# Rescheduling the FFN block's attention value sums: column halves interleaved with the score matmuls on the tensor engine

A Trainium2 kernel in raw Bass, reviewed for correctness before it was run.

## The reference

~~~python
import numpy as np
import jax
import jax.numpy as jnp
def _softmax(x, axis=-1):
    return jax.nn.softmax(x, axis=axis)
def _gelu(x):
    return jax.nn.gelu(x, approximate=True)
def _silu(x):
    return jax.nn.silu(x)
def _sigmoid(x):
    return jax.nn.sigmoid(x)
def _layernorm(x, axis=-1, eps=1e-05):
    m = jnp.mean(x, axis=axis, keepdims=True)
    v = jnp.var(x, axis=axis, keepdims=True)
    return (x - m) / jnp.sqrt(v + eps)
def _scatter_add(tgt, idx, src, axis=0):
    return tgt.at[idx].add(src)
def _segment_sum(src, seg, n):
    return jax.ops.segment_sum(src, seg, n)
kernel_name = 'mk_decoder_preln_d1_seqx_r8_030039'
def setup_inputs(seed: int=0):
    np.random.seed(seed)
    _w = jnp.asarray
    def _rec_inputs():
        import jax
        import jax.numpy as jnp
        _rk = jax.random.key(seed)
        x = -0.0002928 + 1 * jax.random.normal(jax.random.fold_in(_rk, 1), (4, 512, 128), jnp.float32)
        _lenS = 512 - jax.random.randint(jax.random.fold_in(_rk, 7), (4,), 0, max(1, 512 // 4) + 1, jnp.int32)
        _lenS2 = 154 - jax.random.randint(jax.random.fold_in(_rk, 8), (4,), 0, max(1, 154 // 4) + 1, jnp.int32)
        _ctx_1024P = jax.random.normal(jax.random.fold_in(_rk, 11), (4, 16, 128), jnp.float32)
        _ctx_1024c = jax.random.dirichlet(jax.random.fold_in(_rk, 511), 0.3 * jnp.ones((16,), jnp.float32), (4, 154))
        _ctx_1024t = jnp.einsum('bsk,bkd->bsd', _ctx_1024c, _ctx_1024P)
        _ctx_1024t = _ctx_1024t * jax.lax.rsqrt(jnp.mean(jnp.square(_ctx_1024t)) + 1e-12) * 0.953939
        ctx_1024 = -1.39393e-06 + 0.999914 * (_ctx_1024t + 0.3 * jax.random.normal(jax.random.fold_in(_rk, 611), (4, 154, 128), jnp.float32))
        _validS = jnp.arange(512)[None, :] < _lenS[:, None]
        _validS2 = jnp.arange(154)[None, :] < _lenS2[:, None]
        _causal = jnp.tril(jnp.ones((512, 512), dtype=bool))
        mask_Bx1xSxS2_ik1 = jnp.where(jnp.broadcast_to(_validS2[:, None, None, :], (4, 1, 512, 154)), 1, 0).astype(jnp.int32)
        return (x, ctx_1024, mask_Bx1xSxS2_ik1)
    x, ctx_1024, mask_Bx1xSxS2_ik1 = _rec_inputs()
    def _L0_attn_setup():
        import jax, jax.numpy as jnp
        import numpy as np
        D = 128
        key = jax.random.key(seed)
        k0, k1, k2, k3 = jax.random.split(key, 4)
        x = jax.random.normal(k0, (4, 256, D), dtype=jnp.float32)
        Wk = jax.random.normal(k1, (D, D), dtype=jnp.float32) * 0.02
        Wq = jax.random.normal(k2, (D, D), dtype=jnp.float32) * 0.02
        Wv = jax.random.normal(k3, (D, D), dtype=jnp.float32) * 0.02
        return {'x': x, 'Wk': Wk, 'Wq': Wq, 'Wv': Wv}
    _L0_attn_all = _L0_attn_setup()
    _L0_attn_in = {k: v for k, v in _L0_attn_all.items() if k in ('Wk', 'Wq', 'Wv')}
    del _L0_attn_all
    def _L0_xattn_setup():
        import jax, jax.numpy as jnp
        import numpy as np
        D_MODEL = 128
        NUM_HEAD = 16
        D_K = D_MODEL // NUM_HEAD
        def _split_heads(x):
            b, s, _ = x.shape
            return x.reshape(b, s, NUM_HEAD, D_K).transpose(0, 2, 1, 3)
        key = jax.random.key(seed)
        ks = jax.random.split(key, 13)
        B, S = (2, 256)
        s = 1.0 / np.sqrt(D_MODEL)
        return {'q': jax.random.normal(ks[0], (B, S, D_MODEL), jnp.float32), 'k': jax.random.normal(ks[1], (B, S, D_MODEL), jnp.float32), 'v': jax.random.normal(ks[2], (B, S, D_MODEL), jnp.float32), 'mask': jax.random.randint(ks[3], (B, 1, S, S), 0, 2, jnp.int32), 'wq': jax.random.normal(ks[4], (D_MODEL, D_MODEL), jnp.float32) * s, 'bq': jax.random.normal(ks[5], (D_MODEL,), jnp.float32) * 0.02, 'wk': jax.random.normal(ks[6], (D_MODEL, D_MODEL), jnp.float32) * s, 'bk': jax.random.normal(ks[7], (D_MODEL,), jnp.float32) * 0.02, 'wv': jax.random.normal(ks[8], (D_MODEL, D_MODEL), jnp.float32) * s, 'bv': jax.random.normal(ks[9], (D_MODEL,), jnp.float32) * 0.02, 'wo': jax.random.normal(ks[10], (D_MODEL, D_MODEL), jnp.float32) * s, 'bo': jax.random.normal(ks[11], (D_MODEL,), jnp.float32) * 0.02}
    _L0_xattn_all = _L0_xattn_setup()
    _L0_xattn_in = {k: v for k, v in _L0_xattn_all.items() if k in ('wq', 'bq', 'wk', 'bk', 'wv', 'bv', 'wo', 'bo')}
    del _L0_xattn_all
    def _L0_ffn_setup():
        import jax, jax.numpy as jnp
        import numpy as np
        from math import sqrt
        B, S, D, H, E, K, FF = (2, 128, 128, 16, 8, 2, 512)
        HD = D // H
        EPS = 1e-05
        def _rope_cache(seq_len, hd):
            inv_freq = 1.0 / 10000.0 ** (jnp.arange(0, hd, 2, dtype=jnp.float32) / hd)
            t = jnp.arange(seq_len, dtype=jnp.float32)
            freqs = t[:, None] * inv_freq[None, :]
            emb = jnp.concatenate([freqs, freqs], axis=-1)
            return (jnp.cos(emb), jnp.sin(emb))
        def _rotate_half(x):
            x1, x2 = jnp.split(x, 2, axis=-1)
            return jnp.concatenate([-x2, x1], axis=-1)
        def _layernorm(x, g, b):
            m = jnp.mean(x, axis=-1, keepdims=True)
            v = jnp.var(x, axis=-1, keepdims=True)
            return (x - m) * jax.lax.rsqrt(v + EPS) * g + b
        def _forward(x, Wq, bq, Wk, bk, Wv, bv, Wo, bo, Wg, bg, W1, b1, W2, b2, g1, be1, g2, be2):
            bsz, seq, d = x.shape
            q = (x @ Wq + bq).reshape(bsz, seq, H, HD).transpose(0, 2, 1, 3)
            k = (x @ Wk + bk).reshape(bsz, seq, H, HD).transpose(0, 2, 1, 3)
            v = (x @ Wv + bv).reshape(bsz, seq, H, HD).transpose(0, 2, 1, 3)
            cos, sin = _rope_cache(seq, HD)
            cos = cos[None, None]
            sin = sin[None, None]
            q = q * cos + _rotate_half(q) * sin
            k = k * cos + _rotate_half(k) * sin
            scores = jnp.einsum('bhqd,bhkd->bhqk', q, k) / sqrt(HD)
            attn = jax.nn.softmax(scores, axis=-1)
            ao = jnp.einsum('bhqk,bhkd->bhqd', attn, v)
            ao = ao.transpose(0, 2, 1, 3).reshape(bsz, seq, d)
            attn_out = ao @ Wo + bo
            x1 = _layernorm(x + attn_out, g1, be1)
            gate_logits = x1 @ Wg + bg
            gate_probs = jax.nn.softmax(gate_logits, axis=-1)
            topk_p, topk_i = jax.lax.top_k(gate_probs, K)
            topk_p = topk_p / jnp.sum(topk_p, axis=-1, keepdims=True)
            comb = jnp.sum(jax.nn.one_hot(topk_i, E, dtype=x.dtype) * topk_p[..., None], axis=-2)
            h = jax.nn.gelu(jnp.einsum('bsd,edf->bsef', x1, W1) + b1, approximate=False)
            y = jnp.einsum('bsef,efd->bsed', h, W2) + b2
            moe_out = jnp.einsum('bse,bsed->bsd', comb, y)
            return _layernorm(x1 + moe_out, g2, be2)
        key = jax.random.key(seed)
        ks = jax.random.split(key, 20)
        std = 0.02
        p = lambda k, sh: jax.random.normal(k, sh, dtype=jnp.float32) * std
        return {'x': jax.random.normal(ks[0], (B, S, D), dtype=jnp.float32), 'Wq': p(ks[1], (D, D)), 'bq': jnp.zeros((D,), jnp.float32), 'Wk': p(ks[2], (D, D)), 'bk': jnp.zeros((D,), jnp.float32), 'Wv': p(ks[3], (D, D)), 'bv': jnp.zeros((D,), jnp.float32), 'Wo': p(ks[4], (D, D)), 'bo': jnp.zeros((D,), jnp.float32), 'Wg': p(ks[5], (D, E)), 'bg': jnp.zeros((E,), jnp.float32), 'W1': p(ks[6], (E, D, FF)), 'b1': jnp.zeros((E, FF), jnp.float32), 'W2': p(ks[7], (E, FF, D)), 'b2': jnp.zeros((E, D), jnp.float32), 'g1': jnp.ones((D,), jnp.float32), 'be1': jnp.zeros((D,), jnp.float32), 'g2': jnp.ones((D,), jnp.float32), 'be2': jnp.zeros((D,), jnp.float32)}
    _L0_ffn_all = _L0_ffn_setup()
    _L0_ffn_in = {k: v for k, v in _L0_ffn_all.items() if k in ('Wq', 'bq', 'Wk', 'bk', 'Wv', 'bv', 'Wo', 'bo', 'Wg', 'bg', 'W1', 'b1', 'W2', 'b2', 'g1', 'be1', 'g2', 'be2')}
    del _L0_ffn_all
    return {'x': x, 'ctx_1024': ctx_1024, 'mask_Bx1xSxS2_ik1': mask_Bx1xSxS2_ik1, 'L0_attn_Wk': _L0_attn_in['Wk'], 'L0_attn_Wq': _L0_attn_in['Wq'], 'L0_attn_Wv': _L0_attn_in['Wv'], 'L0_xattn_wq': _L0_xattn_in['wq'], 'L0_xattn_bq': _L0_xattn_in['bq'], 'L0_xattn_wk': _L0_xattn_in['wk'], 'L0_xattn_bk': _L0_xattn_in['bk'], 'L0_xattn_wv': _L0_xattn_in['wv'], 'L0_xattn_bv': _L0_xattn_in['bv'], 'L0_xattn_wo': _L0_xattn_in['wo'], 'L0_xattn_bo': _L0_xattn_in['bo'], 'L0_ffn_Wq': _L0_ffn_in['Wq'], 'L0_ffn_bq': _L0_ffn_in['bq'], 'L0_ffn_Wk': _L0_ffn_in['Wk'], 'L0_ffn_bk': _L0_ffn_in['bk'], 'L0_ffn_Wv': _L0_ffn_in['Wv'], 'L0_ffn_bv': _L0_ffn_in['bv'], 'L0_ffn_Wo': _L0_ffn_in['Wo'], 'L0_ffn_bo': _L0_ffn_in['bo'], 'L0_ffn_Wg': _L0_ffn_in['Wg'], 'L0_ffn_bg': _L0_ffn_in['bg'], 'L0_ffn_W1': _L0_ffn_in['W1'], 'L0_ffn_b1': _L0_ffn_in['b1'], 'L0_ffn_W2': _L0_ffn_in['W2'], 'L0_ffn_b2': _L0_ffn_in['b2'], 'L0_ffn_g1': _L0_ffn_in['g1'], 'L0_ffn_be1': _L0_ffn_in['be1'], 'L0_ffn_g2': _L0_ffn_in['g2'], 'L0_ffn_be2': _L0_ffn_in['be2']}
def reference(x, ctx_1024, mask_Bx1xSxS2_ik1, L0_attn_Wk, L0_attn_Wq, L0_attn_Wv, L0_xattn_wq, L0_xattn_bq, L0_xattn_wk, L0_xattn_bk, L0_xattn_wv, L0_xattn_bv, L0_xattn_wo, L0_xattn_bo, L0_ffn_Wq, L0_ffn_bq, L0_ffn_Wk, L0_ffn_bk, L0_ffn_Wv, L0_ffn_bv, L0_ffn_Wo, L0_ffn_bo, L0_ffn_Wg, L0_ffn_bg, L0_ffn_W1, L0_ffn_b1, L0_ffn_W2, L0_ffn_b2, L0_ffn_g1, L0_ffn_be1, L0_ffn_g2, L0_ffn_be2):
    import jax
    import jax.numpy as jnp
    def _L0_attn_ref(x, Wk, Wq, Wv):
        import jax, jax.numpy as jnp
        import numpy as np
        D = 128
        K = x @ Wk
        Q = x @ Wq
        V = x @ Wv
        N = Q.shape[-2]
        d = K.shape[-1]
        scores = jnp.einsum('bnd,bmd->bnm', Q, K) / jnp.sqrt(jnp.float32(d))
        causal = jnp.tril(jnp.ones((N, N), dtype=bool))
        scores = jnp.where(causal[None, :, :], scores, -jnp.inf)
        attn = jax.nn.softmax(scores, axis=-1)
        return attn @ V
    def _L0_xattn_ref(q, k, v, mask, wq, bq, wk, bk, wv, bv, wo, bo):
        import jax, jax.numpy as jnp
        import numpy as np
        D_MODEL = 128
        NUM_HEAD = 16
        D_K = D_MODEL // NUM_HEAD
        def _split_heads(x):
            b, s, _ = x.shape
            return x.reshape(b, s, NUM_HEAD, D_K).transpose(0, 2, 1, 3)
        query = _split_heads(q @ wq + bq)
        key = _split_heads(k @ wk + bk)
        value = _split_heads(v @ wv + bv)
        scale = 1.0 / np.sqrt(D_K).astype(np.float32)
        scores = jnp.einsum('bhqd,bhkd->bhqk', query, key) * scale
        scores = jnp.where(mask == 0, -jnp.inf, scores)
        attn = jax.nn.softmax(scores, axis=-1)
        out = jnp.einsum('bhqk,bhkd->bhqd', attn, value)
        b, h, s, d = out.shape
        out = out.transpose(0, 2, 1, 3).reshape(b, s, h * d)
        return out @ wo + bo
    def _L0_ffn_ref(x, Wq, bq, Wk, bk, Wv, bv, Wo, bo, Wg, bg, W1, b1, W2, b2, g1, be1, g2, be2):
        import jax, jax.numpy as jnp
        import numpy as np
        from math import sqrt
        B, S, D, H, E, K, FF = (2, 128, 128, 16, 8, 2, 512)
        HD = D // H
        EPS = 1e-05
        def _rope_cache(seq_len, hd):
            inv_freq = 1.0 / 10000.0 ** (jnp.arange(0, hd, 2, dtype=jnp.float32) / hd)
            t = jnp.arange(seq_len, dtype=jnp.float32)
            freqs = t[:, None] * inv_freq[None, :]
            emb = jnp.concatenate([freqs, freqs], axis=-1)
            return (jnp.cos(emb), jnp.sin(emb))
        def _rotate_half(x):
            x1, x2 = jnp.split(x, 2, axis=-1)
            return jnp.concatenate([-x2, x1], axis=-1)
        def _layernorm(x, g, b):
            m = jnp.mean(x, axis=-1, keepdims=True)
            v = jnp.var(x, axis=-1, keepdims=True)
            return (x - m) * jax.lax.rsqrt(v + EPS) * g + b
        def _forward(x, Wq, bq, Wk, bk, Wv, bv, Wo, bo, Wg, bg, W1, b1, W2, b2, g1, be1, g2, be2):
            bsz, seq, d = x.shape
            q = (x @ Wq + bq).reshape(bsz, seq, H, HD).transpose(0, 2, 1, 3)
            k = (x @ Wk + bk).reshape(bsz, seq, H, HD).transpose(0, 2, 1, 3)
            v = (x @ Wv + bv).reshape(bsz, seq, H, HD).transpose(0, 2, 1, 3)
            cos, sin = _rope_cache(seq, HD)
            cos = cos[None, None]
            sin = sin[None, None]
            q = q * cos + _rotate_half(q) * sin
            k = k * cos + _rotate_half(k) * sin
            scores = jnp.einsum('bhqd,bhkd->bhqk', q, k) / sqrt(HD)
            attn = jax.nn.softmax(scores, axis=-1)
            ao = jnp.einsum('bhqk,bhkd->bhqd', attn, v)
            ao = ao.transpose(0, 2, 1, 3).reshape(bsz, seq, d)
            attn_out = ao @ Wo + bo
            x1 = _layernorm(x + attn_out, g1, be1)
            gate_logits = x1 @ Wg + bg
            gate_probs = jax.nn.softmax(gate_logits, axis=-1)
            topk_p, topk_i = jax.lax.top_k(gate_probs, K)
            topk_p = topk_p / jnp.sum(topk_p, axis=-1, keepdims=True)
            comb = jnp.sum(jax.nn.one_hot(topk_i, E, dtype=x.dtype) * topk_p[..., None], axis=-2)
            h = jax.nn.gelu(jnp.einsum('bsd,edf->bsef', x1, W1) + b1, approximate=False)
            y = jnp.einsum('bsef,efd->bsed', h, W2) + b2
            moe_out = jnp.einsum('bse,bsed->bsd', comb, y)
            return _layernorm(x1 + moe_out, g2, be2)
        return _forward(x, Wq, bq, Wk, bk, Wv, bv, Wo, bo, Wg, bg, W1, b1, W2, b2, g1, be1, g2, be2)
    x = x + _L0_attn_ref(_layernorm(x, axis=-1), L0_attn_Wk, L0_attn_Wq, L0_attn_Wv)
    x = x + _L0_xattn_ref(_layernorm(x, axis=-1), ctx_1024, ctx_1024, mask_Bx1xSxS2_ik1, L0_xattn_wq, L0_xattn_bq, L0_xattn_wk, L0_xattn_bk, L0_xattn_wv, L0_xattn_bv, L0_xattn_wo, L0_xattn_bo)
    x = x + _L0_ffn_ref(_layernorm(x, axis=-1), L0_ffn_Wq, L0_ffn_bq, L0_ffn_Wk, L0_ffn_bk, L0_ffn_Wv, L0_ffn_bv, L0_ffn_Wo, L0_ffn_bo, L0_ffn_Wg, L0_ffn_bg, L0_ffn_W1, L0_ffn_b1, L0_ffn_W2, L0_ffn_b2, L0_ffn_g1, L0_ffn_be1, L0_ffn_g2, L0_ffn_be2)
    return x
_drawn_inputs = setup_inputs
def setup_inputs(seed=0):
    import zlib
    import numpy as np
    out = dict(_drawn_inputs(seed))
    spreads = {'L0_ffn_bq': (0.0, 0.8),
     'L0_ffn_bk': (0.0, 0.8),
     'L0_ffn_bv': (0.0, 0.646),
     'L0_ffn_bo': (0.0, 0.1),
     'L0_ffn_bg': (0.0, 0.379),
     'L0_ffn_b1': (0.0, 0.8),
     'L0_ffn_b2': (0.0, 0.1),
     'L0_ffn_g1': (1.0, 0.2),
     'L0_ffn_be1': (0.0, 0.1),
     'L0_ffn_g2': (1.0, 0.2),
     'L0_ffn_be2': (0.0, 0.1)}
    factors = {'L0_attn_Wk': 8.0,
     'L0_attn_Wq': 8.0,
     'L0_xattn_bq': 8.0,
     'L0_xattn_bk': 8.0,
     'L0_xattn_bo': 2.897,
     'L0_ffn_Wq': 8.0,
     'L0_ffn_Wk': 8.0,
     'L0_ffn_Wv': 5.103,
     'L0_ffn_Wo': 3.568,
     'L0_ffn_W1': 3.093,
     'L0_ffn_W2': 2.756}
    for name, (base, spread) in spreads.items():
        noise = np.random.default_rng([zlib.crc32(name.encode()), seed]).standard_normal(out[name].shape)
        drawn = base * np.exp(spread * noise) if base else spread * noise
        out[name] = jnp.asarray(drawn.astype(out[name].dtype))
    for name, factor in factors.items():
        out[name] = (out[name] * factor).astype(out[name].dtype)
    return out
~~~

## The kernel before

This version passed the check below.

Parts that the change does not touch are left out, as marked.

~~~python
from contextlib import ExitStack
import numpy as np
import concourse.bass as bass
from concourse import mybir
F32 = mybir.dt.float32
F32R = mybir.dt.float32r
BF16 = mybir.dt.bfloat16
I32 = mybir.dt.int32
ALU = mybir.AluOpType
ACT = mybir.ActivationFunctionType
AX = mybir.AxisListType
P = 128
B = 4
S = 512
T = S // P
D = 128
H = 16
DH = D // H
HG = 4
G = H // HG
BLK = P // HG
KC = 154
KT0 = KC - P
NE = 8
FF = 512
FC = FF // P
NJ = NE * FC
Y_BANKS = (6, 7, 2, 3, 1, 0)
EPS = 1e-5
NEG = -1e30
SCALE_A = float(1.0 / np.sqrt(np.float32(D)))
SCALE_H = float(1.0 / np.sqrt(np.float32(DH)))
ROW_B1 = 0
ROW_XBQ, ROW_XBK, ROW_FBQ, ROW_FBK, ROW_G1, ROW_BE1 = range(NJ, NJ + 6)
NROWS = NJ + 6
COL_FBQR, COL_FBKR = NROWS, NROWS + 1
VEC_XBV, VEC_XBO, VEC_FBV, VEC_FBO, VEC_G2, VEC_BE2 = range(6)
def shape_constants():
# ... lines 39 to 51 left out
    rot = np.zeros((P, P), np.float32)
    half = DH // 2
    for h in range(H):
        for d in range(half):
            rot[h * DH + half + d, h * DH + d] = -1
            rot[h * DH + d, h * DH + half + d] = 1
    inv = (1.0 / np.power(np.float32(10000.0), np.arange(0, DH, 2, dtype=np.float32) / np.float32(DH))).astype(np.float32)
    freqs = np.arange(S, dtype=np.float32)[:, None] * inv[None, :]
    emb = np.concatenate([freqs, freqs], axis=-1).astype(np.float32)
    cos = np.tile(np.cos(emb).T, (H, 1)).astype(np.float32)
    sin = np.tile(np.sin(emb).T, (H, 1)).astype(np.float32)
# ... lines 63 to 65 left out
    misc[:, 8:8 + T * NE] = np.tile(NE - np.arange(NE), T)[None, :]
# ... lines 67 to 79 left out
def build(nc, x, ctx_in, mask, w, consts, comb_dram, out):
    stack = ExitStack()
    with stack:
        def sb(name, shape, dt=F32):
            return stack.enter_context(nc.sbuf_tensor(name, shape, dt))
        def sem(name):
            return stack.enter_context(nc.semaphore(name))
# ... lines 87 to 147 left out
        vxt = sb("vxt", [P, G, P])
        px = sb("px", [P, 2, HG, S])
        pxt = sb("pxt", [P, 2, S])
        pa, pTa = px[:, 0], px[:, 1]
        rope_t, rope_f = px[:, 0], px[:, 1, 0:2]
        combB = px[:].rearrange("p a b s -> p (a b) s")
        ot = sb("ot", [P, G, S])
        sel = ot[:].rearrange("p w (g q) -> p w g q", g=G)
# ... lines 156 to 160 left out
        hat3b = sb("hat3b", [P, T, D])
        vf = sb("vf", [P, T, H, BLK])
        r1 = sb("r1", [P, T, D])
        x1T = sb("x1T", [P, S])
# ... lines 165 to 176 left out
        bank = [stack.enter_context(nc.psum_tensor(f"bank{i}", [P, 512], F32)) for i in range(8)]
        k = {name: sem(name) for name in (
# ... lines 179 to 187 left out
            "b_done",
            "f_proj", "f_rope", "f_full", "f_hi", "f_lo", "f_v", "f_st_mm", "f_qst0", "f_st", "f_s1", "f_max",
            "f_q2_mm", "f_q2", "f_s2", "f_exp", "f_av", "f_ot", "hat3b_ready", "r1_ready",
            "g_logits", "g_shift", "g_exp", "g_comb", "g_turned", "combT_ready", "comb_stored", "comb_loaded",
            "x1_split", "w_hi", "w_lo", "h_ready", "h_act", "h_hi", "h_hi_act", "h_lo", "y_part", "y_scaled", "b2_mm",
# ... lines 193 to 199 left out
        LN = 4
# ... lines 201 to 260 left out
        def _(pool):
            for tile in (ktail, nm):
                pool.memset(tile[:].bitcast(F32), 0.0).then_inc(k["zeroed"], 1)
            for tile in (vx, vxt, vf):
                pool.memset(tile[:], 0.0).then_inc(k["zeroed"], 1)
            pool.memset(mTt[:], 0.0).then_inc(k["zeroed"], 1)
            pool.wait_ge(k["zeroed"], 6)
            pool.memset(vx[:, :, DH:DH + 1], 1.0).then_inc(k["zeroed"], 1)
            pool.memset(vf[:, :, :, DH:DH + 1], 1.0).then_inc(k["zeroed"], 1)
            pool.wait_ge(k["loaded"], 16 * N_LOADS)
            def rstd_of(b, n):
# ... lines 272 to 319 left out
        def _(act):
# ... lines 321 to 340 left out
            def batch(b, last):
# ... lines 342 to 375 left out
                for g in range(G):
                    if g >= 2:
                        act.wait_ge(k["x_av"], G * b + g - 1)
                    for i in range(HG):
                        act.wait_ge(k["x_s2"], H * b + HG * g + i + 1)
                        act.activation(px[:, g % 2, i, :], bank[4 + i][:], ACT.Exp, scale=SCALE_H).then_inc(k["x_exp"], 1)
                    act.wait_ge(k["x_st"], G * b + g + 1)
                    act.activation(pxt[:, g % 2, :], bank[2 * (g % 2)][:], ACT.Exp, scale=SCALE_H).then_inc(k["x_expt"], 1)
# ... lines 384 to 404 left out
                for g in range(G):
                    for c in range(T):
                        for i in range(2):
                            n = (g * T + c) * 2 + i
                            act.wait_ge(k["f_s2"], 2 * T * G * b + n + 1)
                            if g * T + c >= 2:
                                act.wait_ge(k["f_av"], T * G * b + g * T + c - 1)
                            for q in range(2):
                                act.activation(px[:, c % 2, 2 * i + q, :], bank[4 + 2 * i + q][:],
                                               ACT.Exp, scale=SCALE_H).then_inc(k["f_exp"], 1)
                            if c == T - 1 and i == 0 and g + 1 < G:
                                copy_q2(g + 1)
                        if g and c == 0:
                            act.wait_ge(k["f_av"], T * G * b + g * T)
                            act.activation(ot[:, g - 1, :], bank[3][:], ACT.Copy).then_inc(k["f_ot"], 1)
                act.wait_ge(k["f_av"], T * G * (b + 1))
                act.activation(ot[:, G - 1, :], bank[3][:], ACT.Copy).then_inc(k["f_ot"], 1)
                def w_high(e, i):
                    if e >= 2 and i:
                        act.wait_ge(k["y_part"], NJ * b + FC * (e - 1))
                    act.activation(wsp[i][:, 0, e % 2, :], w_of(e, i), ACT.Copy).then_inc(k["w_hi"], 1)
# ... lines 426 to 434 left out
                for j in range(NJ):
# ... lines 436 to 447 left out
                    e, c = divmod(j - 1 - FC, FC)
                    if e >= 0 and e + 2 < NE and c < 2:
                        w_high(e + 2, c)
                if not last:
# ... lines 452 to 458 left out
        def _(dve):
            own = Own(dve, k["dve_own"], DVE_STEPS)
            dve.wait_ge(k["loaded"], 16 * N_LOADS)
            for dst, src in ((eye_r, eye[:]), (eye_b, eye[:]), (tri_b, tri[:]), (sel_r, sel), (rep_b, rep[:])):
                dve.tensor_copy(dst[:], src).then_inc(k["casts"], 1)
            half = DH // 2
            for i in range(2):
                src = wf[:, i, :].rearrange("p (h d) -> p h d", d=DH)
                dst = wfr[:, i, :].rearrange("p (h d) -> p h d", d=DH)
                dve.tensor_scalar(dst[:, :, 0:half], src[:, :, half:DH], -1.0, None, ALU.mult).then_inc(k["casts"], 1)
                dve.tensor_copy(dst[:, :, half:DH], src[:, :, 0:half]).then_inc(k["casts"], 1)
            dve.wait_ge(k["rows_turned"], 1)
            dve.tensor_copy(cols[:, 0:NROWS], bank[0][:, 0:NROWS]).then_inc(k["bias_cols"], 1)
# ... lines 472 to 528 left out
            def batch(b, last):
# ... lines 530 to 609 left out
                dve.wait_ge(k["f_proj"], 5 * b + 5)
                dve.tensor_tensor(vf[:].rearrange("p t h c -> p (t h) c")[:, :, 0:DH],
                                  bank[3][:].rearrange("p (n d) -> p n d", d=DH),
                                  vecs[:, VEC_FBV, :].unsqueeze(1).to_broadcast([P, T, D]).rearrange("p t (h d) -> p t h d", d=DH),
                                  ALU.add).then_inc(k["f_v"], 1)
                for g in range(1, G):
                    for t in range(2 if g == 1 else 1, T):
# ... lines 617 to 685 left out
                for j in range(7, NJ):
# ... lines 687 to 690 left out
                    if j in SCALE_AT:
                        scale_expert(SCALE_AT.index(j))
                    if j == 22 and not last:
                        front_stats(b + 1)
                    if j == 27 and not last:
                        front_rows(b + 1)
                scale_expert(NE - 1)
# ... lines 698 to 720 left out
        def _(pe):
# ... lines 722 to 728 left out
            def keep_warm(n, i):
                for _ in range(n):
                    pe.matmul(bank[i][:], eye_r[:], sel_r[:, 0].rearrange("p g q -> p (g q)"), start=True, stop=True)
            def turn_rows(b, n, src, wait=True):
                for t in range(T):
                    pe.wait_ge(k["ln_hat"], T * (b * LN + n) + t + 1)
                    ins = pe.transpose(bank[0][:, t * P:(t + 1) * P], src[:, t, :], eye[:])
                ins.then_inc(k["ln_turned"], 1)
                if wait:
                    pe.wait_ge(k["ln_T"], b * LN + n + 1)
            def attention_out(b, n, wo):
                for t in range(T):
                    for g in range(G):
                        ins = pe.transpose(bank[4 + t][:, g * P:(g + 1) * P], ot[:, g, t * P:(t + 1) * P], eye[:])
                    ins.then_inc(k["o_turned"], 1)
                for t in range(T):
                    pe.wait_ge(k["on_ready"], T * (2 * b + n) + t + 1)
                    ins = pe.transpose(bank[0][:, t * P:(t + 1) * P], on[:, t, :], eye[:])
                ins.then_inc(k["on_turned"], 1)
                pe.wait_ge(k["onT_ready"], 2 * b + n + 1)
                for t in range(T):
                    ins = pe.matmul(bank[1][:, t * D:(t + 1) * D], onT[:, t * P:(t + 1) * P], wo, start=True, stop=True)
                ins.then_inc(k["o_proj"], 1)
            def blk(hh):
                return slice(BLK * hh, BLK * (hh + 1))
            def front_turn(b):
                turn_rows(b, 0, hat, wait=False)
            def front_keys_queries(b):
                pe.wait_ge(k["ln_T"], b * LN + 1)
                pe.matmul(bank[1][:], wa[:, 0, :], hatT[:], start=True, stop=True).then_inc(k["a_proj"], 1)
                pe.matmul(bank[2][:], wa[:, 1, :], hatT[:], start=True, stop=True).then_inc(k["a_proj"], 1)
            def front_values(b):
                for t in range(T):
                    ins = pe.matmul(bank[3][:, t * D:(t + 1) * D], hatT[:, t * P:(t + 1) * P], wa[:, 2, :], start=True, stop=True)
                ins.then_inc(k["a_proj"], 1)
            def front_scores(b):
                pe.wait_ge(k["a_k"], b + 1)
                pe.wait_ge(k["a_q"], b + 1)
                for t in range(T):
                    n = (t + 1) * P
                    pe.matmul(bank[4 + t][:, 0:n], qTa[:, t * P:(t + 1) * P], kTa[:, 0:n], start=True, stop=True)
                    pe.matmul(bank[4 + t][:, t * P:n], eye_b[:], tri_b[:], start=False, stop=True,
                              skip_group_check=True).then_inc(k["a_scores"], 1)
            def batch(b, last):
                pe.wait_ge(k["a_v"], b + 1)
                for t in range(T):
                    pe.wait_ge(k["a_probs"], T * b + t + 1)
                    for c in range(t + 1):
                        ins = pe.transpose(bank[t][:, c * P:(c + 1) * P], pa[:, t, c * P:(c + 1) * P], eye[:])
                    ins.then_inc(k["a_turned"], 1)
                for t in range(T):
                    pe.wait_ge(k["a_probsT"], T * b + t + 1)
                    for c in range(t + 1):
                        ins = pe.matmul(bank[4][:, t * D:(t + 1) * D], pTa[:, t, c * P:(c + 1) * P], va[:, c, :],
                                        start=(c == 0), stop=(c == t))
                ins.then_inc(k["a_out"], 1)
                pe.wait_ge(k["ctx_loaded"], 32 * b + 32)
                pe.transpose(bank[5][:, 0:P], ctx[:, 0, :], eye[:])
                pe.transpose(bank[5][:, P:KC], ctx[0:KT0, 1, :], eye[0:KT0, 0:KT0]).then_inc(k["c_turned"], 1)
                pe.wait_ge(k["mb_ready"], b + 1)
                for t in range(T):
                    pe.transpose(bank[6][:].bitcast(BF16)[:, t * P:(t + 1) * P], mb[:, t, 0:P], eye_b[:])
                    ins = pe.transpose(bank[7][0:KT0, :].bitcast(BF16)[:, t * P:(t + 1) * P], mb[:, t, P:KC], eye_b[:])
                ins.then_inc(k["m_turned"], 1)
                pe.wait_ge(k["ctxT_ready"], b + 1)
                pe.matmul(bank[1][:, 0:KC], wx[:, 1, :], ctxT[:], start=True, stop=True).then_inc(k["x_proj"], 1)
                pe.matmul(bank[2][:, 0:D], ctxT[:, 0:P], wx[:, 2, :], start=True, stop=True).then_inc(k["x_proj"], 1)
                for hh in range(HG):
                    ins = pe.matmul(bank[3][BLK * hh:BLK * hh + KT0, 0:G * DH], ctxT[:, P:KC],
                                    wx[:, 2, :].rearrange("p (g c) -> p g c", g=G)[:, :, hh * DH:(hh + 1) * DH],
                                    start=True, stop=True)
                ins.then_inc(k["x_proj"], 1)
                pe.wait_ge(k["x_klo"], b + 1)
                pe.wait_ge(k["mT_ready"], b + 1)
                for g in range(G):
                    dst = bank[5 + g // 2][:, (g % 2) * KC:(g % 2 + 1) * KC]
                    pe.matmul(dst, sel_r[:, 2, g, :], khi[:, 0:KC], start=True, stop=False)
                    ins = pe.matmul(dst, sel_r[:, 3, g, :], klo[:, 0:KC], start=False, stop=True)
                    if g % 2:
                        ins.then_inc(k["x_kst_mm"], 1)
                keep_warm(WARM_LN1, 7)
                turn_rows(b, 1, hat)
                pe.matmul(bank[4][:], wx[:, 0, :], hatT[:], start=True, stop=True).then_inc(k["x_qproj"], 1)
                def x_mask(t, i):
                    pe.matmul(bank[i][:, 0:2 * KC], eye_b[:], mb[:, t, :].unsqueeze(1).to_broadcast([P, 2, KC]),
                              start=True, stop=True, skip_group_check=True)
                pe.wait_ge(k["x_kst"], 2 * b + 2)
                for i in (3, 5, 6):
                    x_mask(0, i)
                keep_warm(3, 7)
                pe.wait_ge(k["x_qlo"], b + 1)
                for g in range(G):
                    dst = bank[g if g < 3 else 7][:]
                    pe.matmul(dst, sel_r[:, 0, g, :], qhi[:], start=True, stop=False)
                    pe.matmul(dst, sel_r[:, 1, g, :], qlo[:], start=False, stop=True).then_inc(k["x_qst_mm"], 1)
                keep_warm(2, 4)
                x_mask(0, 4)
                pe.wait_ge(k["x_qst"], G * b + G)
                for i in (0, 1, 2, 7):
                    x_mask(0, i)
                pe.wait_ge(k["x_ktail"], HG * b + HG)
                for t in range(T):
                    for hh in range(HG):
                        if t:
                            pe.wait_ge(k["x_max"], H * b + HG * (t - 1) + hh + 1)
                            x_mask(t, 2 * hh)
                            x_mask(t, 2 * hh + 1)
                        for g in range(G):
                            ins = pe.matmul(bank[2 * hh + g // 2][:, (g % 2) * KC:(g % 2 + 1) * KC],
                                            qst[blk(hh), g, t * P:(t + 1) * P], kst[blk(hh), g, 0:KC],
                                            start=False, stop=True, skip_group_check=True)
                        ins.then_inc(k["x_s1"], 1)
                for g in range(G):
                    if g % 2 == 0:
                        pe.wait_ge(k["x_max"], H * b + H - HG + g // 2 + 1)
                    pe.matmul(bank[g][:], sel_r[:, 0, g, :], qhi[:], start=True, stop=False, skip_group_check=True)
                    pe.matmul(bank[g][:], sel_r[:, 1, g, :], qlo[:], start=False, stop=False, skip_group_check=True)
                pe.wait_ge(k["x_max"], H * b + H)
                for g in range(G):
                    for t in range(T):
                        ins = pe.matmul(bank[g][:, t * P:(t + 1) * P], nm[:, t, g, :], eye_r[:], start=False,
                                        stop=(t == T - 1), skip_group_check=True)
                    ins.then_inc(k["x_q2_mm"], 1)
                def x_sums(g):
                    acc = bank[1 + 2 * (g % 2)]
                    pe.wait_ge(k["x_exp"], H * b + HG * (g + 1))
                    pe.wait_ge(k["x_expt"], G * b + g + 1)
                    if g >= 2:
                        pe.wait_ge(k["ot_ready"], G * b + g - 1)
                    for hh in range(HG):
                        pe.matmul(acc[blk(hh), :], vx[:, HG * g + hh, :], px[:, g % 2, hh, :], start=True,
                                  stop=False, skip_group_check=True)
                    pe.matmul(acc[:], vxt[:, g, :], pxt[:, g % 2, :], start=False, stop=True,
                              skip_group_check=True).then_inc(k["x_av"], 1)
                for g in range(G):
                    pe.wait_ge(k["x_q2"], G * b + g + 1)
                    for hh in range(HG):
                        if g:
                            pe.wait_ge(k["x_exp"], H * b + HG * (g - 1) + hh + 1)
                        pe.matmul(bank[4 + hh][:], eye_b[:], mT[:], start=True, stop=False, skip_group_check=True)
                        pe.matmul(bank[4 + hh][:], kst[blk(hh), g, 0:P], q2st[blk(hh), g, :], start=False,
                                  stop=True, skip_group_check=True).then_inc(k["x_s2"], 1)
                    if g >= 2:
                        pe.wait_ge(k["x_expt"], G * b + g - 1)
                    if g == 1:
                        pe.wait_ge(k["x_q2"], G * b + 3)
                    tail = bank[2 * (g % 2)]
                    pe.matmul(tail[:], rep_b[0:BLK, :], mTt[:], start=True, stop=False, skip_group_check=True)
                    pe.matmul(tail[:], ktail[:, g, :], q2st[:, g, :], start=False, stop=True,
                              skip_group_check=True).then_inc(k["x_st"], 1)
                    if g == 2:
                        pe.wait_ge(k["x_q2"], G * b + 4)
                    if g:
                        x_sums(g - 1)
                x_sums(G - 1)
                pe.wait_ge(k["ot_ready"], G * b + G)
                attention_out(b, 0, wx[:, 3, :])
                keep_warm(WARM_LN2, 3)
                turn_rows(b, 2, hat3)
                for i in range(2):
                    pe.matmul(bank[2 + 2 * i][:], wf[:, i, :], hatT[:], start=True, stop=True).then_inc(k["f_proj"], 1)
                    pe.matmul(bank[3 + 2 * i][:], wfr[:, i, :], hatT[:], start=True, stop=True).then_inc(k["f_proj"], 1)
                def stack_part(g, i):
                    if g == 3 and i == 0:
                        pe.wait_ge(k["f_st"], (2 * G - 1) * b + 3)
                    ins = pe.matmul(bank[ST_BANKS[2 * g + i // 2]][:], sel_r[:, i, g, :], (qhi, qlo, khi, klo)[i][:],
                                    start=(i % 2 == 0), stop=(i % 2 == 1))
                    if i % 2:
                        ins.then_inc(k["f_st_mm"], 1)
                def wait_slot(c):
                    if c >= RING:
                        step = RING_ORDER[c - RING]
                        if len(step) == 1:
                            pe.wait_ge(k["f_q2"], G * b + step[0] + 1)
                        else:
                            g, t, hh = step
                            pe.wait_ge(k["f_max"], H * T * b + (g * T + t) * HG + hh + 1)
                def s1(g, t, hh):
                    wait_slot(RING_ORDER.index((g, t, hh)))
                    pe.matmul(bank[s1_bank(g, t, hh)][:], qst[blk(hh), g, t * P:(t + 1) * P], kst[blk(hh), g, :],
                              start=True, stop=True).then_inc(k["f_s1"], 1)
                def q2(g):
                    wait_slot(RING_ORDER.index((g,)))
                    pe.wait_ge(k["f_max"], H * T * b + (g + 1) * H)
                    dst = bank[q2_bank(g)]
                    pe.matmul(dst[:], sel_r[:, 0, g, :], qhi[:], start=True, stop=False, skip_group_check=True)
                    pe.matmul(dst[:], sel_r[:, 1, g, :], qlo[:], start=False, stop=False, skip_group_check=True)
                    for t in range(T):
                        ins = pe.matmul(dst[:, t * P:(t + 1) * P], nm[:, t, g, :], eye_r[:], start=False,
                                        stop=(t == T - 1), skip_group_check=True)
                    ins.then_inc(k["f_q2_mm"], 1)
                def s2(g, c, i):
                    n = (g * T + c) * 2 + i
                    if n >= 2:
                        pe.wait_ge(k["f_exp"], H * T * b + 2 * (n - 1))
                    for q in range(2):
                        hh = 2 * i + q
                        ins = pe.matmul(bank[4 + hh][:], kst[blk(hh), g, c * P:(c + 1) * P], q2st[blk(hh), g, :],
                                        start=True, stop=True)
                    ins.then_inc(k["f_s2"], 1)
                def sums_of(n):
                    g, c = divmod(n, T)
                    pe.wait_ge(k["f_exp"], H * T * b + (n + 1) * HG)
                    if c == 0 and g:
                        pe.wait_ge(k["f_ot"], G * b + g)
                    for hh in range(HG):
                        ins = pe.matmul(bank[3][blk(hh), :], vf[:, c, HG * g + hh, :], px[:, c % 2, hh, :],
                                        start=(c == 0), stop=(c == T - 1), skip_group_check=True)
                    ins.then_inc(k["f_av"], 1)
                pe.wait_ge(k["f_lo"], 2 * b + 2)
                for i in range(4):
                    stack_part(0, i)
                keep_warm(2, 3)
                pe.wait_ge(k["f_st"], (2 * G - 1) * b + 1)
                pe.wait_ge(k["f_qst0"], b + 1)
                for t in range(T):
                    for hh in range(HG):
                        s1(0, t, hh)
                        if t in (1, 2):
                            stack_part(t, hh)
                        else:
                            keep_warm(1, 3)
                pe.wait_ge(k["f_st"], (2 * G - 1) * b + 3)
                s1(1, 0, 0)
                s1(1, 0, 1)
                q2(0)
                s1(1, 0, 2)
                s1(1, 0, 3)
                for i in range(4):
                    stack_part(3, i)
                pe.wait_ge(k["f_st"], (2 * G - 1) * b + 5)
                for g in range(G):
                    pe.wait_ge(k["f_q2"], G * b + g + 1)
                    for c in range(T):
                        ga, ta = divmod((g + 1) * T + c + 1, T)
                        for i in range(2):
                            if i and g * T + c == 0:
                                pe.wait_ge(k["f_st"], (2 * G - 1) * (b + 1))
                            s2(g, c, i)
                            if i:
                                if g * T + c == 1:
                                    pe.wait_ge(k["f_v"], b + 1)
                                if g * T + c:
                                    sums_of(g * T + c - 1)
                            if ga < G:
                                s1(ga, ta, 2 * i)
                                s1(ga, ta, 2 * i + 1)
                            if c == T - 1 and i == 0 and g + 1 < G:
                                q2(g + 1)
                            if g * T + c == 0:
                                for t in (2 * i, 2 * i + 1):
                                    ins = pe.matmul(bank[3][:, t * D:(t + 1) * D], hatT[:, t * P:(t + 1) * P],
                                                    wf[:, 2, :], start=True, stop=True)
                                if i:
                                    ins.then_inc(k["f_proj"], 1)
                sums_of(G * T - 1)
                pe.wait_ge(k["f_ot"], G * b + G)
                attention_out(b, 1, wf[:, 3, :])
                keep_warm(WARM_LN3, 3)
                turn_rows(b, 3, hat)
                def up(j):
                    e, c = divmod(j, FC)
                    if j >= 2:
                        pe.wait_ge(k["h_act"], NJ * b + j - 1)
                    if j - 2 in HI_ON_ACT:
                        pe.wait_ge(k["h_hi_act"], len(HI_ON_ACT) * b + HI_ON_ACT.index(j - 2) + 1)
                    if c == 0:
                        pe.wait_ge(k["w_lo"], 2 * (NE * b + e) + 1)
                    hi, lo = (wsp[0][:, i, e % 2, c * P:(c + 1) * P] for i in range(2))
                    dst = bank[4 + j % 2][:]
                    pe.matmul(dst, hi, x1hi[:], start=True, stop=False)
                    pe.matmul(dst, lo, x1hi[:], start=False, stop=False)
                    if j == 0:
                        pe.wait_ge(k["x1_split"], b + 1)
                    pe.matmul(dst, hi, x1lo[:], start=False, stop=True).then_inc(k["h_ready"], 1)
                def down(j):
                    e, c = divmod(j, FC)
                    if c == 0:
                        pe.wait_ge(k["w_lo"], 2 * (NE * b + e) + 2)
                        if e == 4:
                            pe.wait_ge(k["rT_begun"], b + 1)
                        if e >= len(Y_BANKS):
                            pe.wait_ge(k["y_scaled"], NE * b + e - len(Y_BANKS) + 1)
                    pe.wait_ge(k["h_lo"], NJ * b + j + 1)
                    hi, lo = (wsp[1][:, i, e % 2, c * P:(c + 1) * P] for i in range(2))
                    dst = bank[Y_BANKS[e % len(Y_BANKS)]][:]
                    pe.matmul(dst, hi, hhi[:, j % 2, :], start=(c == 0), stop=False)
                    pe.matmul(dst, lo, hhi[:, j % 2, :], start=False, stop=False)
                    pe.matmul(dst, hi, hlo[j % 2][:], start=False, stop=(c == FC - 1)).then_inc(k["y_part"], 1)
                for j in range(NJ + 2):
                    if j < NJ:
                        up(j)
                    if j == 0:
                        for t in range(T):
                            ins = pe.matmul(bank[1][:, t * NE:(t + 1) * NE], x1T[:, t * P:(t + 1) * P], wg[:], start=True, stop=True)
                        ins.then_inc(k["g_logits"], 1)
                    if j == NJ and not last:
                        front_turn(b + 1)
                    if j == NJ + 1 and not last:
                        front_keys_queries(b + 1)
                    if j >= 2:
                        down(j - 2)
                    if j == COMB_AT:
                        pe.wait_ge(k["g_comb"], b + 1)
                        for t in range(T):
                            ins = pe.transpose(bank[0][0:NE, t * P:(t + 1) * P], comb[:, t, :], eye[:])
                        ins.then_inc(k["g_turned"], 1)
                    if j == COMB_AT + 3:
                        pe.wait_ge(k["combT_ready"], b + 1)
                        pe.matmul(bank[1][:], b2[:], combT[:], start=True, stop=True).then_inc(k["b2_mm"], 1)
                if not last:
                    front_values(b + 1)
                pe.wait_ge(k["rT_added"], NE * (b + 1))
                for t in range(T):
                    ins = pe.transpose(bank[0][:, t * P:(t + 1) * P], rT[:, t * P:(t + 1) * P], eye[:])
                ins.then_inc(k["r_turned"], 1)
                if not last:
                    front_scores(b + 1)
                    pe.wait_ge(k["end_hat"], T * (b + 1))
            front_turn(0)
            front_keys_queries(0)
            front_values(0)
            front_scores(0)
            with pe.Fori(0, B - 1) as b:
                batch(b, False)
            batch(B - 1, True)
HI_ON_ACT = (7, 8, 19, 20, 23, 24, 27, 28, 30, 31)
WARM_LN1, WARM_LN2, WARM_LN3 = 14, 14, 14
COMB_AT = 9
SCALE_AT = (18, 19, 20, 21, 23, 26, 30)
RING = 3
N_LOADS = 22 + 6 + 7
ACT_STEPS = 1
DVE_STEPS = 69
FRONT_STEPS = 14
RING_ORDER = [(0, t, hh) for t in range(T) for hh in range(HG)]
for _g in range(G):
    _next = [(_g + 1, t, hh) for t in range(T) for hh in range(HG) if _g + 1 < G]
    RING_ORDER += _next[:2] + [(_g,)] + _next[2:]
ST_BANKS = (4, 5, 6, 7, 4, 5, 6, 7)
def s1_bank(g, t, hh):
    return RING_ORDER.index((g, t, hh)) % RING
def q2_bank(g):
    return RING_ORDER.index((g,)) % RING
_WEIGHTS = [
    "L0_attn_Wk", "L0_attn_Wq", "L0_attn_Wv", "L0_xattn_wq", "L0_xattn_bq", "L0_xattn_wk", "L0_xattn_bk",
    "L0_xattn_wv", "L0_xattn_bv", "L0_xattn_wo", "L0_xattn_bo", "L0_ffn_Wq", "L0_ffn_bq", "L0_ffn_Wk",
    "L0_ffn_bk", "L0_ffn_Wv", "L0_ffn_bv", "L0_ffn_Wo", "L0_ffn_bo", "L0_ffn_Wg", "L0_ffn_bg", "L0_ffn_W1",
    "L0_ffn_b1", "L0_ffn_W2", "L0_ffn_b2", "L0_ffn_g1", "L0_ffn_be1", "L0_ffn_g2", "L0_ffn_be2",
]
def kernel(**inputs):
    import concourse.bacc as _bacc
    from concourse import mybir as _mybir
    from concourse.bass_utils import run_bass_kernel_spmd as _run
    nc = _bacc.Bacc("TRN2", target_bir_lowering=False, num_devices=1)
    arrays = {}
    def given(name, a):
        a = np.ascontiguousarray(a)
        arrays[f"in_{name}"] = a
        return nc.dram_tensor(f"in_{name}", a.shape, _mybir.dt.from_np(a.dtype), kind="ExternalInput").ap()
    x = given("x", inputs["x"])
    ctx = given("ctx_1024", inputs["ctx_1024"])
    mask = given("mask", inputs["mask_Bx1xSxS2_ik1"])
    w = {n: given(n, inputs[n]) for n in _WEIGHTS}
    consts = {n: given(f"const_{n}", a) for n, a in shape_constants().items()}
    comb = nc.dram_tensor("gate_weights", (NE, S), F32, kind="Internal").ap()
    out = nc.dram_tensor("out_0", (B, S, D), F32, kind="ExternalOutput").ap()
    build(nc, x, ctx, mask, w, consts, comb, out)
    r = _run(nc, [arrays], core_ids=[0])
    return r.results[0]["out_0"]
~~~

## The change

The probability-times-value sums of the FFN block's self-attention were issued as one run of four 512-column matmuls per key chunk, between two groups of score matmuls. The change cuts each chunk's sums into two 256-column halves. One half is placed in each of the two inner steps, between the two first-pass score matmuls of that step, so that the tensor engine's work is spread more evenly while other engines drain the score banks. The chunk's completion semaphore `f_av` is raised only with the second half.

~~~diff
--- before.py
+++ after.py
@@ -925,17 +925,19 @@
                         hh = 2 * i + q
                         ins = pe.matmul(bank[4 + hh][:], kst[blk(hh), g, c * P:(c + 1) * P], q2st[blk(hh), g, :],
                                         start=True, stop=True)
                     ins.then_inc(k["f_s2"], 1)
-                def sums_of(n):
+                def sums_of(n, half):
                     g, c = divmod(n, T)
                     pe.wait_ge(k["f_exp"], H * T * b + (n + 1) * HG)
                     if c == 0 and g:
                         pe.wait_ge(k["f_ot"], G * b + g)
+                    cut = slice(half * S // 2, (half + 1) * S // 2)
                     for hh in range(HG):
-                        ins = pe.matmul(bank[3][blk(hh), :], vf[:, c, HG * g + hh, :], px[:, c % 2, hh, :],
+                        ins = pe.matmul(bank[3][blk(hh), cut], vf[:, c, HG * g + hh, :], px[:, c % 2, hh, cut],
                                         start=(c == 0), stop=(c == T - 1), skip_group_check=True)
-                    ins.then_inc(k["f_av"], 1)
+                    if half:
+                        ins.then_inc(k["f_av"], 1)
                 pe.wait_ge(k["f_lo"], 2 * b + 2)
                 for i in range(4):
                     stack_part(0, i)
                 keep_warm(2, 3)
@@ -964,15 +966,15 @@
                         for i in range(2):
                             if i and g * T + c == 0:
                                 pe.wait_ge(k["f_st"], (2 * G - 1) * (b + 1))
                             s2(g, c, i)
-                            if i:
-                                if g * T + c == 1:
-                                    pe.wait_ge(k["f_v"], b + 1)
-                                if g * T + c:
-                                    sums_of(g * T + c - 1)
                             if ga < G:
                                 s1(ga, ta, 2 * i)
+                            if g * T + c == 1 and i == 0:
+                                pe.wait_ge(k["f_v"], b + 1)
+                            if g * T + c:
+                                sums_of(g * T + c - 1, i)
+                            if ga < G:
                                 s1(ga, ta, 2 * i + 1)
                             if c == T - 1 and i == 0 and g + 1 < G:
                                 q2(g + 1)
                             if g * T + c == 0:
@@ -980,9 +982,10 @@
                                     ins = pe.matmul(bank[3][:, t * D:(t + 1) * D], hatT[:, t * P:(t + 1) * P],
                                                     wf[:, 2, :], start=True, stop=True)
                                 if i:
                                     ins.then_inc(k["f_proj"], 1)
-                sums_of(G * T - 1)
+                sums_of(G * T - 1, 0)
+                sums_of(G * T - 1, 1)
                 pe.wait_ge(k["f_ot"], G * b + G)
                 attention_out(b, 1, wf[:, 3, :])
                 keep_warm(WARM_LN3, 3)
                 turn_rows(b, 3, hat)
~~~

## The check

The check is the build for the chip, then a run in the instruction-level simulator with its race detector on. The run must end, and the outputs must be finite and agree with the reference within bounds. The ways it can end:

A. it passes
B. a data race: two accesses to the same memory (SBUF, PSUM or DRAM) that nothing orders, a PSUM bank conflict among them
C. a semaphore race: a wait that different increments can meet, or an increment or clear that is not ordered with a wait and can change what the wait sees
D. deadlock or hang: instructions wait on each other for ever, whether the build finds the cycle, the simulator stops, or the run times out
E. NaN or inf turns up in an output or on the way
F. wrong values: finite, but they differ from the reference by more than the check allows
G. a read of memory that was never written or still holds another tile's data, or an access out of bounds
H. the build refuses the kernel: no space, an operand or instruction that the hardware rules do not allow, or a check of the builder such as low-precision accumulation
I. the chip stops the program with an error

## The review, before the run

**Accumulation in bank 3 (highest risk).** Every matmul of `sums_of` uses `start=(c == 0), stop=(c == T - 1)`. The group for one head group `g` stays open over four chunks.

Before the change, each quadrant `blk(hh)` of bank 3 got one start matmul over all 512 columns, then three accumulating ones. Now each quadrant gets two start matmuls at c = 0: one on columns 0:256, then one on 256:512.

The Trainium skill's PSUM page says that a start matmul clears the written-bits of the whole 2 KiB bank on the quadrants it writes, not just of the columns it names. Trace quadrant hh for one `g`:

- c=0, half 0, start: columns 0:256 hold chunk 0, and their bits are set.
- c=0, half 1, start: the bits of all 512 columns are cleared, then those of 256:512 are set. The data in 0:256 stays, with its bits now clear.
- c=1, half 0, no start: the bits of 0:256 are clear, so the write replaces chunk 0 with chunk 1 instead of adding.
- c=1, half 1: the bits are set, so it adds correctly.
- c=2 and c=3 add in both halves.

At `f_av`, columns 256:512 hold chunks 0 to 3, but columns 0:256 hold only chunks 1 to 3. Queries 0 to 255 of every batch and head lose keys 0 to 127.

Nothing else restores the bits. Between the two halves the engine issues `s1` and `q2` into the ring banks 0 to 2 and `s2` into banks 4 to 7. `skip_group_check=True` silences the check of open groups.

Elsewhere the kernel respects the rule. `x_mask` starts both column halves with a single matmul over `0:2 * KC`, and the per-`t` groups in bank 4 finish one before the next starts.

**Size of the error.** The ones column of `vf` loses chunk 0 as well, so the result is a properly normalised softmax over 384 keys. It stays finite: the remaining exponentials are positive and should not underflow at these score sizes. With `Wq` and `Wk` scaled by 8 the attention is far from uniform, so dropping a quarter of the keys changes `attn_out` for half the tokens. That then passes through the layernorm and top-2 routing. This is far beyond rounding.

**Semaphore counts.** `f_av` still rises once per chunk, on the last matmul of half 1: T*G = 16 per batch, as its readers expect. Both halves wait on the same `f_exp` value, which is harmless.

**Deadlock.**
- With n = g*T+c-1, the first half waits for `f_exp` ≥ 4(n+1), counted within the batch. The following `s2(g, c, 1)` already needed that count.
- ACT's exponentials for chunk n need `f_av` ≥ n-1, met by the sums issued in trip n-1.
- `f_ot` for `g` needs the sums of chunk gT-1, whose second half is issued in trip (g,0). PE waits for it in trip (g,1).
- `copy_q2` comes after the first two exponentials of chunk T-1. PE reaches `q2(g + 1)` after needing only the exponentials of chunk T-2.

**`f_v` moved earlier.** PE now waits before `s1(1, 2, 1)`. On DVE the `vf` write precedes the loop that starts at t=2 for g=1, so it does not need that score matmul. `f_proj` reaches 5b+5 in trip 0. No cycle.

**Races.** `px[:, c % 2]` is rewritten only after `f_av`, which comes after both halves. ACT copies bank 3 after `f_av`, and the next group's first half waits for `f_ot`. The V projection in bank 3 is consumed before `f_v`, which precedes the first sum.

**Shapes.** `cut` is 0:256, then 256:512, and is applied alike to output and moving operand. Dtypes and partitions are unchanged. The tail calls both halves.

**Least trust:** `start=(c == 0)` together with `bank[3][blk(hh), cut]`.

A 3%, B 1%, C 0.5%, D 1%, E 1%, F 92%, G 0.5%, H 1%, I 0%.

Forecast: F.

## The result

The version gave wrong values.

~~~text
output 0 (4, 512, 128): relative error 9.061e-02 (under 2e-2 is asked for); farthest at (2, 32, 76): 2.202467918395996 for -0.8691650032997131
~~~

## The repair

A later version passed the same check. Against the failing version:

~~~diff
--- before.py
+++ after.py
@@ -928,19 +928,19 @@
                     ins.then_inc(k["f_s2"], 1)
                 def sums_of(n, half):
                     g, c = divmod(n, T)
                     pe.wait_ge(k["f_exp"], H * T * b + (n + 1) * HG)
                     if c == 0 and g:
                         pe.wait_ge(k["f_ot"], G * b + g)
                     cut = slice(half * S // 2, (half + 1) * S // 2)
                     for hh in range(HG):
                         ins = pe.matmul(bank[3][blk(hh), cut], vf[:, c, HG * g + hh, :], px[:, c % 2, hh, cut],
-                                        start=(c == 0), stop=(c == T - 1), skip_group_check=True)
+                                        start=(c == 0 and half == 0), stop=(c == T - 1), skip_group_check=True)
                     if half:
                         ins.then_inc(k["f_av"], 1)
                 pe.wait_ge(k["f_lo"], 2 * b + 2)
                 for i in range(4):
                     stack_part(0, i)
                 keep_warm(2, 3)
                 pe.wait_ge(k["f_st"], (2 * G - 1) * b + 1)
                 pe.wait_ge(k["f_qst0"], b + 1)
                 for t in range(T):
~~~

## Why

**The fault.** Two lines of the new `sums_of` are at fault together: the column cut `bank[3][blk(hh), cut]` and the unchanged `start=(c == 0)`. Before the change, one matmul per quadrant opened each group over all 512 columns. Now two matmuls with start set open the same bank and quadrant, one per column half, and the group stays open over four chunks.

The Trainium skill's PSUM page states that a start matmul clears the written-bits of the whole 2 KiB bank on every quadrant it writes, and leaves the data alone. A later matmul without start adds where the bit is set and replaces where it is clear. The output `blk(hh)` is 32 partitions, exactly one quadrant, and 512 fp32 columns are exactly one bank.

**Order of events, for one `g` and one `hh`:**

1. c=0, half 0, start: all bits are cleared. Columns 0:256 receive chunk 0 and their bits are set.
2. c=0, half 1, start: all bits are cleared again, those of 0:256 included. Columns 256:512 receive chunk 0.
3. c=1, half 0, no start: the bits of 0:256 are clear, so chunk 1 replaces chunk 0.
4. c=1, half 1: the bits are set, so chunk 1 is added.
5. c=2 and c=3 add in both halves.

Columns 256:512 end with four chunks and columns 0:256 with three. The columns are queries and each chunk is 128 keys, so queries 0 to 255 lose keys 0 to 127. The ones column of `vf` passes through the same matmuls and loses the same chunk. The division that follows, in lines left out here, therefore normalises over 384 keys for those queries, and the result is finite and plausible.

**The message.** It reports a relative error of 9.061e-02 against 2e-2, farthest at (2, 32, 76). Token 32 lies in the damaged half, as the trace requires. After this attention the block works token by token, so the trace predicts that tokens 256 to 511 are right; the message lists one element and does not show this.

**The repair.** One expression changes: `start=(c == 0 and half == 0)`. Half 0 of chunk 0 now clears the bits of the whole bank and quadrant, columns 256:512 included. Half 1 of chunk 0 runs without start, finds its bits clear, and replaces whatever the previous head group or the V projection left there. From c=1 on, both halves find their bits set and add.

This cures the fault; it does not hide it, because chunk 0 now reaches both halves. It depends on half 0 being issued first and on no other matmul writing bank 3 between the halves. Both hold: `sums_of(g * T + c - 1, i)` runs with i = 0 and then 1, and the matmuls in between go to banks 0 to 2 (`s1`, `q2`) and 4 to 7 (`s2`). The V projection writes bank 3 only in the trip with `g * T + c == 0`, before any sum.

**What has nothing to do with it.** The earlier `f_v` wait, the placement of the halves among the `s1` calls, `if half:` before the `f_av` increment, and the two tail calls all stay in the version that passed. `skip_group_check=True` stays too; it was already there before the change. It makes no wrong value itself.

**Not settled.** No run shows how much of the error comes from the lost keys directly and how much from tokens whose top-2 experts changed as a result. Keeping start on both halves but giving each half its own bank would be another cure, if a bank were free (not run).

## On a chip

The fault would do harm on a chip: the first 256 queries would lose their first key chunk and the kernel would end without an error. This rests on the Trainium skill's PSUM page, which reports the bank-wide clearing as measured on trn2 and says such a mistake shows only against a reference; no chip run of this kernel is shown.

## The review in hindsight

The review named the cause and chose the right letter. The deciding step was to trace the bits instead of the addresses: "c=0, half 1, start: the bits of all 512 columns are cleared, then those of 256:512 are set." The two halves touch disjoint columns, so a check of addresses alone would have found nothing wrong.

It then followed the state to c=1 and gave the exact loss, keys 0 to 127 for queries 0 to 255. The reported farthest element, at token 32, agrees with that. It also observed that the ones column loses the same chunk, which separated finite wrong values from NaN or inf.

Closing the semaphore counts, the moved `f_v` wait and the reuse of `px` was sound: all of those lines remain in the version that passed. Its statement that the error would be "far beyond rounding" was argued without a number, but the run bears it out at about four and a half times the bound.

## What to carry to other kernels

When one accumulating matmul is split by columns within a PSUM bank, look again at every start flag: start clears the written-bits of the whole bank on the quadrants written, not only of the columns named. If the pieces stay open across later chunks, only the first piece issued in that bank and quadrant may carry start; the others find their bits clear and overwrite. Confirm that the piece with start is issued first and that no other matmul writes that bank and quadrant from then until the last chunk of every piece is in.
